# A change to a kernel

A Trainium2 kernel in Tile for eight cores. Each change is traced through the code before it is run; then its result is given, and at the end why.

## The reference

~~~python
import numpy as np
import jax
import jax.numpy as jnp
def _softmax(x, axis=-1):
    return jax.nn.softmax(x, axis=axis)
def _gelu(x):
    return jax.nn.gelu(x, approximate=True)
def _silu(x):
    return jax.nn.silu(x)
def _sigmoid(x):
    return jax.nn.sigmoid(x)
def _layernorm(x, axis=-1, eps=1e-05):
    m = jnp.mean(x, axis=axis, keepdims=True)
    v = jnp.var(x, axis=axis, keepdims=True)
    return (x - m) / jnp.sqrt(v + eps)
def _scatter_add(tgt, idx, src, axis=0):
    return tgt.at[idx].add(src)
def _segment_sum(src, seg, n):
    return jax.ops.segment_sum(src, seg, n)
kernel_name = 'mk_seq_postln_d1_jaxref_r4_360aa1'
def setup_float32(seed: int=0):
    np.random.seed(seed)
    _w = jnp.asarray
    def _L0_attn_setup():
        import math
        import jax, jax.numpy as jnp
        import numpy as np
        EPS_SUM = 1e-07
        EPS_NORM = 1e-12
        def _l2norm(x, axis):
            n = jnp.sqrt(jnp.sum(x * x, axis=axis, keepdims=True))
            return x / jnp.maximum(n, EPS_NORM)
        key = jax.random.key(0)
        ks = jax.random.split(key, 5)
        b, N, C = (4, 1024, 256)
        x = jax.random.normal(ks[0], (b, N, C), dtype=jnp.float32)
        Wqkv = jax.random.normal(ks[1], (C, 3 * C), dtype=jnp.float32) / math.sqrt(C)
        bqkv = jax.random.normal(ks[2], (3 * C,), dtype=jnp.float32) * 0.01
        Wln = jax.random.normal(ks[3], (C, C), dtype=jnp.float32) / math.sqrt(C)
        bln = jax.random.normal(ks[4], (C,), dtype=jnp.float32) * 0.01
        return {'x': x, 'Wqkv': Wqkv, 'bqkv': bqkv, 'Wln': Wln, 'bln': bln}
    _L0_attn_in = _L0_attn_setup()
    def _L0_ffn_setup():
        import jax, jax.numpy as jnp
        import numpy as np
        B, S, D = (4, 1024, 256)
        E, H = (16, 128)
        key = jax.random.key(0)
        k0, k1, k2, k3 = jax.random.split(key, 4)
        std = 1.0 / np.sqrt(D)
        input_tensor = jax.random.normal(k0, (B, S, D), dtype=jnp.float32)
        expert_sel = jax.random.normal(k1, (E, D), dtype=jnp.float32) * std
        keys = jax.random.normal(k2, (E, D, H), dtype=jnp.float32) * std
        values = jax.random.normal(k3, (E, H, D), dtype=jnp.float32) * (1.0 / np.sqrt(E * H))
        return {'input_tensor': input_tensor, 'expert_sel': expert_sel, 'keys': keys, 'values': values}
    _L0_ffn_in = _L0_ffn_setup()
    _d = {'L0_attn_x': _L0_attn_in['x'], 'L0_attn_Wqkv': _L0_attn_in['Wqkv'], 'L0_attn_bqkv': _L0_attn_in['bqkv'], 'L0_attn_Wln': _L0_attn_in['Wln'], 'L0_attn_bln': _L0_attn_in['bln'], 'L0_ffn_expert_sel': _L0_ffn_in['expert_sel'], 'L0_ffn_keys': _L0_ffn_in['keys'], 'L0_ffn_values': _L0_ffn_in['values']}
    _x0 = _d['L0_attn_x']
    _d['L0_attn_x'] = jax.random.normal(jax.random.fold_in(jax.random.key(0), 1), (8, 1024, 256), dtype=_x0.dtype)
    del _x0
    return _d
def reference_float32(L0_attn_x, L0_attn_Wqkv, L0_attn_bqkv, L0_attn_Wln, L0_attn_bln, L0_ffn_expert_sel, L0_ffn_keys, L0_ffn_values):
    def _L0_attn_ref(x, Wqkv, bqkv, Wln, bln):
        import math
        import jax, jax.numpy as jnp
        import numpy as np
        EPS_SUM = 1e-07
        EPS_NORM = 1e-12
        def _l2norm(x, axis):
            n = jnp.sqrt(jnp.sum(x * x, axis=axis, keepdims=True))
            return x / jnp.maximum(n, EPS_NORM)
        b, N, C = x.shape
        qkv = x @ Wqkv + bqkv
        q, k, v = jnp.split(qkv, 3, axis=2)
        q = q - q.mean(axis=2, keepdims=True)
        k = k - k.mean(axis=2, keepdims=True)
        q2 = q * q
        k2 = k * k
        q2 = q2 / (q2.sum(axis=2, keepdims=True) + EPS_SUM)
        q2 = _l2norm(q2, axis=-1)
        k2 = k2 / (k2.sum(axis=2, keepdims=True) + EPS_SUM)
        k2 = _l2norm(k2, axis=-2)
        kv = jnp.einsum('bnc,bnd->bcd', k2, v)
        t2 = jnp.einsum('bnc,bcd->bnd', q2, kv) / math.sqrt(N)
        return (v + t2) @ Wln + bln
    def _L0_ffn_ref(input_tensor, expert_sel, keys, values):
        import jax, jax.numpy as jnp
        import numpy as np
        B, S, D = (4, 1024, 256)
        E, H = (16, 128)
        sel = jax.nn.sigmoid(jnp.einsum('bsd,ed->bse', input_tensor, expert_sel))
        scores = jax.nn.relu(jnp.einsum('bsd,edh->bseh', input_tensor, keys))
        out = jnp.einsum('bseh,ehv,bse->bsv', scores, values, sel)
        return out
    x = L0_attn_x
    x = _layernorm(x + _L0_attn_ref(x, L0_attn_Wqkv, L0_attn_bqkv, L0_attn_Wln, L0_attn_bln), axis=-1)
    x = _layernorm(x + _L0_ffn_ref(x, L0_ffn_expert_sel, L0_ffn_keys, L0_ffn_values), axis=-1)
    return x
_drawn_inputs = setup_float32
def setup_float32(seed=0):
    import zlib
    import numpy as np
    out = dict(_drawn_inputs(seed))
    spreads = {}
    factors = {'L0_attn_bln': 8.0}
    for name, (base, spread) in spreads.items():
        noise = np.random.default_rng([zlib.crc32(name.encode()), seed]).standard_normal(out[name].shape)
        drawn = base * np.exp(spread * noise) if base else spread * noise
        out[name] = jnp.asarray(drawn.astype(out[name].dtype))
    for name, factor in factors.items():
        out[name] = (out[name] * factor).astype(out[name].dtype)
    return out
def setup_inputs():
    return {k: jnp.asarray(v).astype(jnp.bfloat16) for k, v in setup_float32(0).items()}
def reference(**inputs):
    out = reference_float32(**{k: v.astype(jnp.float32) for k, v in inputs.items()})
    return jax.tree.map(lambda v: v.astype(jnp.bfloat16), out)
~~~

## The kernel

This version passes the check below.

~~~python
import concourse.bass as bass
import concourse.tile as tile
from concourse import mybir
from concourse.libnrt import PhysicalAddress, logical_to_physical_core_id
from concourse.replica_groups import get_dma_mask_from_physical
P = 128
N = 1024
C = 256
T = N // P
E = 16
G = 4
PIECES = ((0, 2), (2, 2), (4, 1), (5, 1), (6, 1), (7, 1))
BF = mybir.dt.bfloat16
FP = mybir.dt.float32
ACT = mybir.ActivationFunctionType
ALU = mybir.AluOpType
def input_shard_spec():
    return {"L0_attn_x": (("core_a", "core_b", "hbm"), None, None)}
def _phys(arm, rank):
    base = arm.logical - arm.logical % 8
    return logical_to_physical_core_id(base + rank, arm.node_id_4, trn_type="TRN2")
def kernel(tc, ins, outs):
    nc = tc.nc
    x = ins["L0_attn_x"]
    wqkv = ins["L0_attn_Wqkv"]
    bqkv = ins["L0_attn_bqkv"]
    wln = ins["L0_attn_Wln"]
    bln = ins["L0_attn_bln"]
    esel = ins["L0_ffn_expert_sel"]
    keys = ins["L0_ffn_keys"]
    values = ins["L0_ffn_values"]
    out = outs[0]
    with (
        tc.sbuf_pool(name="cst", bufs=1) as cst,
        tc.sbuf_pool(name="wk", bufs=8) as wk,
        tc.psum_pool(name="pb", bufs=4) as pb,
        tc.tile_pool(name="dr", bufs=1, space=bass.MemoryType.DRAM) as dr,
    ):
        o_sb = [cst.tile([P, n, C], BF, name=f"o{p}") for p, (_, n) in enumerate(PIECES)]
        recv = [cst.tile([P, 7, n * C], BF, name=f"recv{p}") for p, (_, n) in enumerate(PIECES)]
        with tc.manual_schedule():
            _compute(tc, ins, cst, wk, pb, dr, o_sb)
        ov = out[:, :, :].rearrange("r (p t) c -> p r t c", t=T)
        with tc.collective(replica_groups=[list(range(8))], shared_outs=[r[:] for r in recv],
                           sems=len(PIECES)) as cc:
            for arm in tc.SwitchCoreId([mybir.EngineType.Pool, mybir.EngineType.SP]):
                rank = arm.logical % 8
                if rank == 0:
                    me = arm.pa.phys
                    inc = sum(bin(get_dma_mask_from_physical(_phys(arm, r), me)).count("1") for r in range(1, 8))
                    cc.wait_entry_barrier(synchronizes=[r[:] for r in recv])
                    for p, (t0, n) in enumerate(PIECES):
                        nc.sync.dma_start(out=ov[:, 0, t0:t0 + n, :], in_=o_sb[p][:])
                        cc.wait_inc(cc.sems[p], inc, acquire=[recv[p][:]])
                        nc.sync.dma_start(out=ov[:, 1:8, t0:t0 + n, :].rearrange("p r t c -> p r (t c)"),
                                          in_=recv[p][:])
                else:
                    dst = _phys(arm, 0)
                    pa = PhysicalAddress.from_phys(dst, node_id=arm.node_id_4)
                    mask = get_dma_mask_from_physical(arm.pa.phys, dst)
                    for p in range(len(PIECES)):
                        cc.remote_dma(recv[p][:, rank - 1, :], o_sb[p][:].rearrange("p t c -> p (t c)"),
                                      remote_sem=cc.sems[p], pid=pa.pnc, routing_id=pa.rid,
                                      dma_engine_mask=mask)
def _compute(tc, ins, cst, wk, pb, dr, o_sb):
    nc = tc.nc
    x, wqkv, bqkv = ins["L0_attn_x"], ins["L0_attn_Wqkv"], ins["L0_attn_bqkv"]
    wln, bln = ins["L0_attn_Wln"], ins["L0_attn_bln"]
    esel, keys, values = ins["L0_ffn_expert_sel"], ins["L0_ffn_keys"], ins["L0_ffn_values"]
    x_sb = [cst.tile([P, 2, C], BF, name=f"x_sb{g}") for g in range(G)]
    wq_sb = cst.tile([P, 2, C], BF, name="wq_sb")
    wk_sb = cst.tile([P, 2, C], BF, name="wk_sb")
    wv_sb = cst.tile([P, 2, C], BF, name="wv_sb")
    wln_sb = cst.tile([P, 2, C], BF, name="wln_sb")
    brow = cst.tile([P, 512], BF, name="brow")
    browc = cst.tile([P, 512], BF, name="browc")
    bvcol = cst.tile([P, 2], BF, name="bvcol")
    blnb = cst.tile([P, C], BF, name="blnb")
    es_sb = cst.tile([P, C], BF, name="es_sb")
    keys_sb = [cst.tile([P, 4, 2, P], BF, name=f"keys_sb{j}") for j in range(4)]
    val_sb = [cst.tile([P, 4, C], BF, name=f"val_sb{j}") for j in range(4)]
    ident = cst.tile([P, P], BF, name="ident")
    row0 = cst.tile([P, P], BF, name="row0")
    ones = cst.tile([P, 1], BF, name="ones")
    eps5 = cst.tile([P, 1], FP, name="eps5")
    mhalf = cst.tile([P, 2], FP, name="mhalf")
    selp = [cst.tile([P, P], BF, name=f"selp{g}") for g in range(G)]
    dum = cst.tile([P, 2], FP, name="dum")
    warm = cst.tile([P, 512], BF, name="warm")
    nc.gpsimd.memset(ident[:], 0.0)
    nc.gpsimd.affine_select(out=ident[:], in_=ident[:], compare_op=ALU.not_equal, fill=1.0,
                            base=0, pattern=[[-1, P]], channel_multiplier=1)
    nc.vector.memset(warm[:], 0.0)
    nc.vector.memset(eps5[:], 1e-5)
    nc.vector.memset(es_sb[:], 0.0)
    nc.vector.memset(browc[:], 0.0)
    nc.vector.memset(row0[:], 0.0)
    nc.vector.memset(row0[0:1, :], 1.0)
    nc.vector.memset(ones[:], 1.0)
    nc.vector.memset(mhalf[:], -0.5)
    xd = x[0].rearrange("(p t) c -> p t c", t=T)
    wd = wqkv[:, :].rearrange("(p k) n -> p k n", k=2)
    kd = keys[:, :, :].rearrange("e (p k) h -> p e k h", k=2)
    vd = values[:, :, :].rearrange("e h d -> h e d")
    nc.sync.dma_start(out=wk_sb[:], in_=wd[:, :, C:2 * C])
    nc.sync.dma_start(out=x_sb[0][:], in_=xd[:, 0:2, :])
    nc.sync.dma_start(out=brow[0:1, :], in_=bqkv[0:512].rearrange("(o n) -> o n", o=1))
    nc.sync.dma_start(out=x_sb[1][:], in_=xd[:, 2:4, :])
    nc.sync.dma_start(out=wv_sb[:], in_=wd[:, :, 2 * C:3 * C])
    nc.sync.dma_start(out=wln_sb[:], in_=wln[:, :].rearrange("(p k) n -> p k n", k=2))
    nc.sync.dma_start(out=x_sb[2][:], in_=xd[:, 4:6, :])
    nc.sync.dma_start(out=x_sb[3][:], in_=xd[:, 6:8, :])
    nc.sync.dma_start(out=wq_sb[:], in_=wd[:, :, 0:C])
    nc.sync.dma_start(out=es_sb[0:E, :], in_=esel[:, :])
    for j in range(4):
        nc.sync.dma_start(out=keys_sb[j][:], in_=kd[:, 4 * j:4 * j + 4])
    for j in range(4):
        nc.sync.dma_start(out=val_sb[j][:], in_=vd[:, 4 * j:4 * j + 4])
    nc.gpsimd.dma_start(out=bvcol[:], in_=bqkv[512:768].rearrange("(p k) -> p k", k=2))
    nc.gpsimd.dma_start(out=blnb[:], in_=bln[:].rearrange("(o n) -> o n", o=1).to_broadcast([P, C]))
    for g in range(G):
        nc.gpsimd.memset(selp[g][:], 0.0)
    nc.scalar.activation(out=dum[:, 0:1], in_=eps5[:], func=ACT.Sqrt)
    def warmup(n):
        ps = pb.tile([P, 512], FP, name="psw0", tag="acc0", bufs=1)
        for i in range(n):
            nc.tensor.matmul(ps[:], warm[:, 0:P], warm[:], start=True, stop=True)
    junk = cst.tile([P, C], BF, name="junk")
    def wsum(src, name):
        sm = cst.tile([P, 2], FP, name=f"{name}_sum")
        for k in range(2):
            nc.scalar.activation(out=junk[:], in_=src[:, k, :], func=ACT.Identity, accum_out=sm[:, k:k + 1])
        return sm
    def wcenter(dst, src, sm):
        for k in range(2):
            nc.vector.tensor_scalar(out=dst[:, k, :], in0=src[:, k, :], scalar1=sm[:, k:k + 1], scalar2=None,
                                    op0=ALU.subtract)
    def tomean(sm):
        nc.vector.tensor_scalar(out=sm[:], in0=sm[:], scalar1=1.0 / C, scalar2=None, op0=ALU.mult)
    def bsum(g):
        sm = cst.tile([1, 1], FP, name=f"brow_sum{g}")
        nc.vector.reduce_sum(out=sm[:], in_=brow[0:1, g * C:(g + 1) * C], axis=mybir.AxisListType.X)
        return sm
    def bcenter(g, sm):
        sl = slice(g * C, (g + 1) * C)
        nc.vector.tensor_scalar(out=browc[0:1, sl], in0=brow[0:1, sl], scalar1=sm[:], scalar2=None,
                                op0=ALU.subtract)
    wkc = cst.tile([P, 2, C], BF, name="wkc")
    wqc = cst.tile([P, 2, C], BF, name="wqc")
    xT = [cst.tile([P, 2, 512], BF, name=f"xT{h}") for h in range(2)]
    def xtrans(g):
        ps = pb.tile([P, 2, 2 * P], BF, name="psT", tag="tr", bufs=2)
        for i in range(2):
            for k in range(2):
                nc.tensor.transpose(ps[:, k, i * P:(i + 1) * P], x_sb[g][:, i, k::2], ident[:])
        return ps
    def xevac(g, ps, eng):
        dst = xT[g // 2][:, :, (g % 2) * 2 * P:(g % 2 + 1) * 2 * P]
        if eng is nc.scalar:
            nc.scalar.copy(out=dst, in_=ps[:])
        else:
            nc.vector.tensor_copy(out=dst, in_=ps[:])
    def xt(t, k):
        return xT[t // 4][:, k, (t % 4) * P:(t % 4 + 1) * P]
    k2n = cst.tile([P, T, C], BF, name="k2n")
    k4n = cst.tile([P, T, C], BF, name="k4n")
    vb = cst.tile([P, T, C], BF, name="vb")
    xb = cst.tile([P, T, C], FP, name="xb")
    xv = cst.tile([P, T, C], FP, name="xv")
    bvb = cst.tile([P, C], FP, name="bvb")
    wvp = cst.tile([P, 2, C], BF, name="wvp")
    kps, k2s, kss = {}, {}, {}
    def k_mm(g):
        ps = pb.tile([P, 2, C], FP, name="psk", tag="big", bufs=4)
        for i in range(2):
            for k in range(2):
                nc.tensor.matmul(ps[:, i, :], xt(2 * g + i, k), wkc[:, k, :], start=k == 0, stop=False)
            nc.tensor.matmul(ps[:, i, :], row0[:], browc[:, C:2 * C], start=False, stop=True)
        kps[g] = ps
    def k_sq(g):
        k2s[g] = wk.tile([P, 2, C], BF, name="k2", bufs=4)
        kss[g] = wk.tile([P, 2], FP, name="ks", bufs=4)
        for i in range(2):
            nc.scalar.activation(out=k2s[g][:, i, :], in_=kps[g][:, i, :], func=ACT.Square,
                                 accum_out=kss[g][:, i:i + 1])
    def k_beta(g):
        b = kss[g]
        nc.vector.tensor_scalar(out=b[:], in0=b[:], scalar1=1e-7, scalar2=None, op0=ALU.add)
        nc.vector.reciprocal(out=b[:], in_=b[:])
    def k_norm(g):
        for i in range(2):
            nc.vector.tensor_scalar(out=k2n[:, 2 * g + i, :], in0=k2s[g][:, i, :], scalar1=kss[g][:, i:i + 1],
                                    scalar2=None, op0=ALU.mult)
    def k_sq2(g):
        nc.scalar.activation(out=k4n[:, 2 * g:2 * g + 2, :], in_=k2n[:, 2 * g:2 * g + 2, :], func=ACT.Square)
    def xb_add(g):
        nc.gpsimd.tensor_tensor(out=xb[:, 2 * g:2 * g + 2, :], in0=x_sb[g][:],
                                in1=blnb[:].unsqueeze(1).to_broadcast([P, 2, C]), op=ALU.add)
    vps = {}
    def v_mm(g):
        ps = pb.tile([P, 2, C], FP, name="psvv", tag="big", bufs=4)
        for i in range(2):
            for k in range(2):
                nc.tensor.matmul(ps[:, i, :], xt(2 * g + i, k), wvp[:, k, :], start=k == 0, stop=k == 1)
        vps[g] = ps
    def v_ev(g):
        sl = slice(2 * g, 2 * g + 2)
        nc.vector.tensor_tensor(out=vb[:, sl, :], in0=vps[g][:], in1=bvb[:].unsqueeze(1).to_broadcast([P, 2, C]),
                                op=ALU.add)
        nc.gpsimd.tensor_tensor(out=xv[:, sl, :], in0=vb[:, sl, :], in1=xb[:, sl, :], op=ALU.add)
    acc = {}
    def kv_mm(g):
        if g == 0:
            for cb in range(2):
                acc[cb] = pb.tile([P, C], FP, name=f"pskv{cb}", tag=f"acc{cb}", bufs=1)
        for t in (2 * g, 2 * g + 1):
            for cb in range(2):
                nc.tensor.matmul(acc[cb][:], k2n[:, t, cb * P:(cb + 1) * P], vb[:, t, :],
                                 start=t == 0, stop=t == T - 1)
    def ks_mm(g):
        if g == 0:
            acc["s"] = pb.tile([P, 2], FP, name="psks", tag="tr", bufs=2)
        for t in (2 * g, 2 * g + 1):
            for cb in range(2):
                nc.tensor.matmul(acc["s"][:, cb:cb + 1], k4n[:, t, cb * P:(cb + 1) * P], ones[:],
                                 start=t == 0 and cb == 0, stop=t == T - 1 and cb == 1, skip_group_check=True)
    q2T = [cst.tile([P, 2, 512], BF, name=f"q2T{h}") for h in range(2)]
    q4T = [cst.tile([P, 2, 512], BF, name=f"q4T{h}") for h in range(2)]
    bq = cst.tile([P, 2], FP, name="bq")
    qps = {}
    def q_mm(h, cb):
        ps = pb.tile([P, 512], FP, name="psq", tag="big", bufs=4)
        for k in range(2):
            nc.tensor.matmul(ps[:], wqc[:, k, cb * P:(cb + 1) * P], xT[h][:, k, :], start=k == 0, stop=k == 1)
        qps[h, cb] = ps
    def q_sq(h, cb):
        nc.scalar.activation(out=q2T[h][:, cb, :], in_=qps[h, cb][:], func=ACT.Square, bias=bq[:, cb:cb + 1])
    def q_sq2(h, cb):
        nc.vector.tensor_tensor(out=q4T[h][:, cb, :], in0=q2T[h][:, cb, :], in1=q2T[h][:, cb, :], op=ALU.mult)
    alpha = cst.tile([P, T], FP, name="alpha")
    def a_mm(h):
        ps = pb.tile([P, 4], FP, name="ps4", tag="tr", bufs=2)
        for tt in range(4):
            for cb in range(2):
                nc.tensor.matmul(ps[:, tt:tt + 1], q4T[h][:, cb, tt * P:(tt + 1) * P], ones[:],
                                 start=cb == 0, stop=cb == 1)
        return ps
    def a_rec(h):
        a = alpha[:, 4 * h:4 * h + 4]
        nc.vector.tensor_scalar(out=a, in0=a, scalar1=1e-19, scalar2=None, op0=ALU.max)
        nc.vector.reciprocal(out=a, in_=a)
    warmup(5)
    wks = cst.tile([P, 2], FP, name="wk_sum")
    nc.scalar.activation(out=junk[:], in_=wk_sb[:, 0, :], func=ACT.Identity, accum_out=wks[:, 0:1])
    nc.vector.reduce_sum(out=wks[:, 1:2], in_=wk_sb[:, 1, :], axis=mybir.AxisListType.X)
    p0 = xtrans(0)
    xevac(0, p0, nc.scalar)
    bs1 = bsum(1)
    tomean(wks)
    tomean(bs1)
    wcenter(wkc, wk_sb, wks)
    bcenter(1, bs1)
    p1 = xtrans(1)
    xevac(1, p1, nc.vector)
    k_mm(0)
    bs0 = bsum(0)
    tomean(bs0)
    bcenter(0, bs0)
    k_sq(0)
    pst = pb.tile([P, 2, C], BF, name="pst", tag="tr", bufs=2)
    for kj in range(2):
        for ki in range(2):
            nc.tensor.transpose(pst[:, kj, ki * P:(ki + 1) * P], wv_sb[:, ki, kj::2], ident[:])
    wvT = cst.tile([P, 2, C], BF, name="wvT")
    nc.vector.tensor_copy(out=wvT[:], in_=pst[:])
    k_mm(1)
    psw = [pb.tile([P, C], FP, name=f"psw{ki}", tag="big", bufs=4) for ki in range(2)]
    for ki in range(2):
        for kj in range(2):
            nc.tensor.matmul(psw[ki][:], wvT[:, kj, ki * P:(ki + 1) * P], wln_sb[:, kj, :],
                             start=kj == 0, stop=kj == 1)
    nc.vector.tensor_copy(out=wvp[:, 0, :], in_=psw[0][:])
    nc.scalar.copy(out=wvp[:, 1, :], in_=psw[1][:])
    p2 = xtrans(2)
    xevac(2, p2, nc.vector)
    bvrep = cst.tile([P, 2, P], BF, name="bvrep")
    nc.gpsimd.tensor_copy(out=bvrep[:], in_=bvcol[:].unsqueeze(2).to_broadcast([P, 2, P]))
    for g in range(G):
        xb_add(g)
    psv = pb.tile([P, C], FP, name="psv", tag="acc1", bufs=1)
    for kj in range(2):
        nc.tensor.matmul(psv[:], bvrep[:, kj, :], wln_sb[:, kj, :], start=kj == 0, stop=kj == 1)
    nc.vector.tensor_copy(out=bvb[:], in_=psv[:])
    k_sq(1)
    k_beta(0)
    p3 = xtrans(3)
    k_norm(0)
    v_mm(0)
    xevac(3, p3, nc.scalar)
    k_sq2(0)
    wqs = wsum(wq_sb, "wq")
    v_ev(0)
    k_mm(2)
    k_beta(1)
    k_norm(1)
    v_mm(1)
    k_sq(2)
    k_sq2(1)
    k_mm(3)
    kv_mm(0)
    ks_mm(0)
    v_ev(1)
    tomean(wqs)
    wcenter(wqc, wq_sb, wqs)
    v_mm(2)
    k_sq(3)
    psb = pb.tile([P, 2], FP, name="psb", tag="tr", bufs=2)
    for cb in range(2):
        nc.tensor.matmul(psb[:, cb:cb + 1], browc[:, cb * P:(cb + 1) * P], row0[:, 0:1], start=True, stop=True)
    kv_mm(1)
    ks_mm(1)
    k_beta(2)
    nc.vector.tensor_copy(out=bq[:], in_=psb[:])
    k_norm(2)
    k_sq2(2)
    v_ev(2)
    q_mm(0, 0)
    q_sq(0, 0)
    k_beta(3)
    k_norm(3)
    k_sq2(3)
    v_mm(3)
    q_mm(0, 1)
    v_ev(3)
    q_sq2(0, 0)
    kv_mm(2)
    ks_mm(2)
    q_sq(0, 1)
    ks_mm(3)
    gam = cst.tile([P, 2], FP, name="gam")
    nc.scalar.activation(out=gam[:], in_=acc["s"][:], func=ACT.Sqrt)
    q_mm(1, 0)
    q_sq(1, 0)
    q_sq2(0, 1)
    nc.vector.tensor_scalar(out=gam[:], in0=gam[:], scalar1=1e-12, scalar2=32.0, op0=ALU.max, op1=ALU.mult)
    nc.vector.reciprocal(out=gam[:], in_=gam[:])
    q_mm(1, 1)
    pa0 = a_mm(0)
    q_sq(1, 1)
    kv_mm(3)
    q_sq2(1, 0)
    kvs = cst.tile([P, 2, C], BF, name="kvs")
    nc.scalar.activation(out=alpha[:, 0:4], in_=pa0[:], func=ACT.Sqrt)
    nc.scalar.activation(out=kvs[:, 0, :], in_=acc[0][:], func=ACT.Identity, scale=gam[:, 0:1])
    nc.vector.tensor_scalar(out=kvs[:, 1, :], in0=acc[1][:], scalar1=gam[:, 1:2], scalar2=None, op0=ALU.mult)
    a_rec(0)
    q_sq2(1, 1)
    esT = cst.tile([P, 2, P], BF, name="esT")
    pse = pb.tile([P, 2, P], BF, name="pse", tag="tr", bufs=2)
    for k in range(2):
        nc.tensor.transpose(pse[:, k, :], es_sb[:, k::2], ident[:])
    r16 = cst.tile([P, T, C], BF, name="r16")
    rs = cst.tile([P, T], FP, name="rs")
    rT = [cst.tile([P, 2, 2 * P], BF, name=f"rT{g}") for g in range(G)]
    tps, rr, mm = {}, {}, {}
    def t2_mm(g):
        if g == 0:
            tps[g] = [pb.tile([P, C], FP, name=f"pst2{i}", tag="big", bufs=4)[:] for i in range(2)]
        elif g == 1:
            ps = pb.tile([P, 2, C], FP, name="pst2", tag="big", bufs=4)
            tps[g] = [ps[:, i, :] for i in range(2)]
        else:
            ps = pb.tile([P, 2, C], FP, name="pst2a", tag=f"acc{g - 2}", bufs=1)
            tps[g] = [ps[:, i, :] for i in range(2)]
        for i in range(2):
            t = 2 * g + i
            for cb in range(2):
                nc.tensor.matmul(tps[g][i], q2T[t // 4][:, cb, (t % 4) * P:(t % 4 + 1) * P], kvs[:, cb, :],
                                 start=cb == 0, stop=cb == 1)
    def r_add(g):
        rr[g] = [wk.tile([P, C], FP, name="r", bufs=6) for i in range(2)]
        mm[g] = wk.tile([P, 2], FP, name="m", bufs=4)
        for i in range(2):
            t = 2 * g + i
            nc.vector.scalar_tensor_tensor(out=rr[g][i][:], in0=tps[g][i], scalar=alpha[:, t:t + 1],
                                           in1=xv[:, t, :], op0=ALU.mult, op1=ALU.add, accum_out=mm[g][:, i:i + 1])
        nc.vector.tensor_scalar(out=mm[g][:], in0=mm[g][:], scalar1=-1.0 / C, scalar2=None, op0=ALU.mult)
    def r_center(g, engs):
        for i in range(2):
            t = 2 * g + i
            if engs[i] is nc.vector:
                nc.vector.tensor_scalar(out=r16[:, t, :], in0=rr[g][i][:], scalar1=mm[g][:, i:i + 1], scalar2=None,
                                        op0=ALU.add)
            else:
                nc.scalar.activation(out=r16[:, t, :], in_=rr[g][i][:], func=ACT.Identity, bias=mm[g][:, i:i + 1])
    def r_trans(g):
        ps = pb.tile([P, 2, 2 * P], BF, name="psT2", tag="tr", bufs=2)
        for i in range(2):
            for k in range(2):
                nc.tensor.transpose(ps[:, k, i * P:(i + 1) * P], r16[:, 2 * g + i, k::2], ident[:])
        return ps
    def r_stat(g):
        mv = wk.tile([P, 2, 2], FP, name="mv", bufs=4)
        sts = [wk.tile([P, 6], FP, name="st") for i in range(2)]
        for i in range(2):
            nc.vector.bn_stats(out=sts[i][:], in_=r16[:, 2 * g + i, :])
        for i in range(2):
            nc.vector.bn_aggr(out=mv[:, i, :], in_=sts[i][:])
        a = rs[:, 2 * g:2 * g + 2]
        nc.vector.tensor_scalar(out=a, in0=mv[:, :, 1], scalar1=1e-5, scalar2=None, op0=ALU.add)
        nc.gpsimd.tensor_tensor(out=a, in0=a, in1=mhalf[:], op=ALU.pow)
    seld = [dr.tile([E, 2, P], BF, name=f"seld{g}") for g in range(G)]
    selB = [cst.tile([P, E, 2 * P], BF, name=f"selB{g}") for g in range(G)]
    lps, sgs = {}, {}
    def lg_mm(g):
        ps = pb.tile([P, 2, E], FP, name="psl", tag="tr", bufs=2)
        for i in range(2):
            for k in range(2):
                nc.tensor.matmul(ps[:, i, :], rT[g][:, k, i * P:(i + 1) * P], esT[:, k, 0:E],
                                 start=k == 0, stop=k == 1)
        lps[g] = ps
    def lg_sig(g):
        sgs[g] = wk.tile([P, 2, E], FP, name="sg", bufs=4)
        for i in range(2):
            t = 2 * g + i
            nc.scalar.activation(out=sgs[g][:, i, :], in_=lps[g][:, i, :], func=ACT.Sigmoid, scale=rs[:, t:t + 1])
    def lg_mul(g):
        for i in range(2):
            t = 2 * g + i
            nc.vector.tensor_scalar(out=selp[g][:, i:2 * E:2], in0=sgs[g][:, i, :], scalar1=rs[:, t:t + 1],
                                    scalar2=None, op0=ALU.mult)
    def sel_out(g):
        psx = pb.tile([P, P], BF, name="psx", tag="tr", bufs=2)
        nc.tensor.transpose(psx[:], selp[g][:], ident[:])
        selT = wk.tile([2 * E, P], BF, name="selT", bufs=4)
        nc.vector.tensor_copy(out=selT[:], in_=psx[0:2 * E, :])
        nc.sync.dma_start(out=seld[g][:].rearrange("e i n -> (e i) n"), in_=selT[:])
        for j in range(4):
            src = seld[g][4 * j:4 * j + 4].rearrange("(o e) i n -> o e (i n)", o=1)
            nc.sync.dma_start(out=selB[g][:, 4 * j:4 * j + 4, :], in_=src.to_broadcast([P, 4, 2 * P]))
    hs = [cst.tile([P, E, 2 * P], BF, name=f"hs{g}") for g in range(G)]
    def f1(g, j):
        ps = pb.tile([P, 2, 2 * P], FP, name="psf", tag="big", bufs=4)
        for i in range(2):
            e = 2 * j + i
            for k in range(2):
                nc.tensor.matmul(ps[:, i, :], keys_sb[e // 4][:, e % 4, k, :], rT[g][:, k, :],
                                 start=k == 0, stop=k == 1)
        nc.scalar.activation(out=hs[g][:, 2 * j:2 * j + 2, :], in_=ps[:], func=ACT.Relu)
    def gate(g, j):
        sl = slice(2 * j, 2 * j + 2)
        nc.vector.tensor_tensor(out=hs[g][:, sl, :], in0=hs[g][:, sl, :], in1=selB[g][:, sl, :], op=ALU.mult)
    def f2acc(t):
        return pb.tile([P, C], FP, name="pso", tag=f"acc{t % 2}", bufs=1)
    def f2(ps, t, e0, e1):
        g, i = divmod(t, 2)
        for e in range(e0, e1):
            nc.tensor.matmul(ps[:], hs[g][:, e, i * P:(i + 1) * P], val_sb[e // 4][:, e % 4, :],
                             start=e == 0, stop=e == E - 1)
    ln = {}
    def ln_a(ps, t):
        y = wk.tile([P, C], FP, name="y", bufs=4)
        nc.vector.scalar_tensor_tensor(out=y[:], in0=r16[:, t, :], scalar=rs[:, t:t + 1], in1=ps[:],
                                       op0=ALU.mult, op1=ALU.add)
        st = wk.tile([P, 6], FP, name="st2")
        mv = wk.tile([P, 2], FP, name="mv2")
        nc.vector.bn_stats(out=st[:], in_=y[:])
        nc.vector.bn_aggr(out=mv[:], in_=st[:])
        ln[t] = (y, mv)
        if t < 2:
            sd = wk.tile([P, 1], FP, name="sd")
            nc.vector.tensor_scalar(out=sd[:], in0=mv[:, 1:2], scalar1=1e-5, scalar2=None, op0=ALU.add)
            nc.gpsimd.tensor_tensor(out=sd[:], in0=sd[:], in1=mhalf[:, 0:1], op=ALU.pow)
            ln[t] = (y, mv, sd)
    def ln_b(t):
        p = [i for i, (t0, n) in enumerate(PIECES) if t0 <= t < t0 + n][0]
        if t < 2:
            y, mv, sd = ln[t]
        else:
            y, mv = ln[t]
            sd = wk.tile([P, 1], FP, name="sd")
            nc.scalar.activation(out=sd[:], in_=mv[:, 1:2], func=ACT.Sqrt, bias=eps5[:])
            nc.vector.reciprocal(out=sd[:], in_=sd[:])
        nc.vector.tensor_scalar(out=o_sb[p][:, t - PIECES[p][0], :], in0=y[:], scalar1=mv[:, 0:1],
                                scalar2=sd[:], op0=ALU.subtract, op1=ALU.mult)
    DV, AC = nc.vector, nc.scalar
    t2_mm(0)
    r_add(0)
    t2_mm(1)
    pa1 = a_mm(1)
    nc.scalar.copy(out=esT[:], in_=pse[:])
    r_center(0, (DV, DV))
    nc.scalar.activation(out=alpha[:, 4:8], in_=pa1[:], func=ACT.Sqrt)
    nc.scalar.activation(out=dum[:, 1:2], in_=eps5[:], func=ACT.Sigmoid)
    t2_mm(2)
    t2_mm(3)
    for k in range(2):
        p = pb.tile([P, 2 * P], BF, name="psT2", tag="tr", bufs=2)
        for i in range(2):
            nc.tensor.transpose(p[:, i * P:(i + 1) * P], r16[:, i, k::2], ident[:])
        if k:
            nc.scalar.copy(out=rT[0][:, k, :], in_=p[:])
        else:
            nc.vector.tensor_copy(out=rT[0][:, k, :], in_=p[:])
    f1(0, 0)
    r_stat(0)
    f1(0, 1)
    lg_mm(0)
    r_add(1)
    f1(0, 2)
    lg_sig(0)
    r_center(1, (DV, DV))
    lg_mul(0)
    f1(0, 3)
    f1(0, 4)
    f1(0, 5)
    sel_out(0)
    p = r_trans(1)
    nc.vector.tensor_copy(out=rT[1][:], in_=p[:])
    a_rec(1)
    r_stat(1)
    f1(0, 6)
    r_add(2)
    f1(0, 7)
    f1(1, 0)
    lg_mm(1)
    r_center(2, (DV, DV))
    f1(1, 1)
    f1(1, 2)
    lg_sig(1)
    lg_mul(1)
    f1(1, 3)
    f1(1, 4)
    p = r_trans(2)
    nc.vector.tensor_copy(out=rT[2][:], in_=p[:])
    f1(1, 5)
    sel_out(1)
    r_stat(2)
    f1(1, 6)
    f1(1, 7)
    ps0 = f2acc(0)
    for j in range(4):
        f1(2, j)
        if j == 0:
            lg_mm(2)
        gate(0, 2 * j)
        gate(0, 2 * j + 1)
        if j == 2:
            lg_sig(2)
        if j == 3:
            lg_mul(2)
            r_add(3)
        f2(ps0, 0, 4 * j, 4 * j + 4)
    ps1 = f2acc(1)
    f1(2, 4)
    r_center(3, (AC, AC))
    ln_a(ps0, 0)
    f2(ps1, 1, 0, 4)
    f1(2, 5)
    sel_out(2)
    p = r_trans(3)
    nc.scalar.copy(out=rT[3][:], in_=p[:])
    gate(1, 0)
    gate(1, 1)
    ln_b(0)
    f2(ps1, 1, 4, 8)
    f1(2, 6)
    r_stat(3)
    lg_mm(3)
    gate(1, 2)
    gate(1, 3)
    f2(ps1, 1, 8, 12)
    f1(2, 7)
    gate(1, 4)
    gate(1, 5)
    f2(ps1, 1, 12, 16)
    ps0 = f2acc(2)
    f2(ps0, 2, 0, 8)
    ln_a(ps1, 1)
    lg_sig(3)
    nc.scalar.activation(out=dum[:, 0:1], in_=eps5[:], func=ACT.Sqrt)
    gate(1, 6)
    gate(1, 7)
    lg_mul(3)
    sel_out(3)
    ln_b(1)
    f2(ps0, 2, 8, 16)
    for j in range(3):
        gate(2, j)
    ps1 = f2acc(3)
    f2(ps1, 3, 0, E)
    ln_a(ps0, 2)
    for j in range(3, 6):
        gate(2, j)
    ln_b(2)
    for j in range(6, 8):
        gate(2, j)
    ps0 = f2acc(4)
    for j in range(4):
        f1(3, j)
        f2(ps0, 4, 4 * j, 4 * j + 4)
        if j == 0:
            ln_a(ps1, 3)
        if j == 1:
            ln_b(3)
        gate(3, j)
    ps1 = f2acc(5)
    for j in range(4):
        f1(3, 4 + j)
        f2(ps1, 5, 4 * j, 4 * j + 4)
        if j == 0:
            ln_a(ps0, 4)
        if j == 1:
            ln_b(4)
        gate(3, 4 + j)
    for t in (6, 7):
        ps0 = f2acc(t)
        f2(ps0, t, 0, E)
        ln_a(ps1, t - 1)
        ln_b(t - 1)
        ps1 = ps0
    ln_a(ps1, 7)
    ln_b(7)
~~~

## The check

Each version is built for the chip and then run in the instruction-level simulator with its race detector on. The run must end, and the outputs must be finite and agree with the reference within bounds. A version can fail by a data race, a semaphore race, a deadlock, NaN or inf, wrong values, a read of memory that it has not written, or a refusal by the build. The simulator fills memory that was never written with NaN and refuses most reads of bytes that still belong to an earlier tile. Tile gives a tile its slot at its first write; tiles of one tag take their slots in the order in which the code first writes them, while other ready work may be reordered; a deadlock over slots is found when the kernel is built.

## Change 1, to the kernel above

~~~diff
--- before.py
+++ after.py
@@ -98,14 +98,16 @@
     nc.vector.memset(row0[0:1, :], 1.0)
     nc.vector.memset(ones[:], 1.0)
     nc.vector.memset(mhalf[:], -0.5)
+    half = cst.tile([P, 4], FP, name="half")
+    nc.vector.memset(half[:], 0.5)
     xd = x[0].rearrange("(p t) c -> p t c", t=T)
     wd = wqkv[:, :].rearrange("(p k) n -> p k n", k=2)
     kd = keys[:, :, :].rearrange("e (p k) h -> p e k h", k=2)
     vd = values[:, :, :].rearrange("e h d -> h e d")
+    nc.sync.dma_start(out=x_sb[0][:], in_=xd[:, 0:2, :])
     nc.sync.dma_start(out=wk_sb[:], in_=wd[:, :, C:2 * C])
-    nc.sync.dma_start(out=x_sb[0][:], in_=xd[:, 0:2, :])
+    nc.sync.dma_start(out=x_sb[1][:], in_=xd[:, 2:4, :])
     nc.sync.dma_start(out=brow[0:1, :], in_=bqkv[0:512].rearrange("(o n) -> o n", o=1))
-    nc.sync.dma_start(out=x_sb[1][:], in_=xd[:, 2:4, :])
     nc.sync.dma_start(out=wv_sb[:], in_=wd[:, :, 2 * C:3 * C])
     nc.sync.dma_start(out=wln_sb[:], in_=wln[:, :].rearrange("(p k) n -> p k n", k=2))
     nc.sync.dma_start(out=x_sb[2][:], in_=xd[:, 4:6, :])
@@ -171,17 +173,25 @@
     wvp = cst.tile([P, 2, C], BF, name="wvp")
     kps, k2s, kss = {}, {}, {}
     def k_mm(g):
-        ps = pb.tile([P, 2, C], FP, name="psk", tag="big", bufs=4)
+        if g == 0:
+            ps = [pb.tile([P, C], FP, name=f"psk{i}", tag="big", bufs=4)[:] for i in range(2)]
+        else:
+            pk = pb.tile([P, 2, C], FP, name="psk", tag="big", bufs=4)
+            ps = [pk[:, i, :] for i in range(2)]
         for i in range(2):
             for k in range(2):
-                nc.tensor.matmul(ps[:, i, :], xt(2 * g + i, k), wkc[:, k, :], start=k == 0, stop=False)
-            nc.tensor.matmul(ps[:, i, :], row0[:], browc[:, C:2 * C], start=False, stop=True)
+                nc.tensor.matmul(ps[i], xt(2 * g + i, k), wkc[:, k, :], start=k == 0, stop=False)
+            if g:
+                nc.tensor.matmul(ps[i], row0[:], browc[:, C:2 * C], start=False, stop=True)
+        if g == 0:
+            for i in range(2):
+                nc.tensor.matmul(ps[i], row0[:], browc[:, C:2 * C], start=False, stop=True)
         kps[g] = ps
     def k_sq(g):
         k2s[g] = wk.tile([P, 2, C], BF, name="k2", bufs=4)
         kss[g] = wk.tile([P, 2], FP, name="ks", bufs=4)
         for i in range(2):
-            nc.scalar.activation(out=k2s[g][:, i, :], in_=kps[g][:, i, :], func=ACT.Square,
+            nc.scalar.activation(out=k2s[g][:, i, :], in_=kps[g][i], func=ACT.Square,
                                  accum_out=kss[g][:, i:i + 1])
     def k_beta(g):
         b = kss[g]
@@ -249,19 +259,19 @@
         a = alpha[:, 4 * h:4 * h + 4]
         nc.vector.tensor_scalar(out=a, in0=a, scalar1=1e-19, scalar2=None, op0=ALU.max)
         nc.vector.reciprocal(out=a, in_=a)
-    warmup(5)
+    warmup(4)
+    p0 = xtrans(0)
+    xevac(0, p0, nc.vector)
     wks = cst.tile([P, 2], FP, name="wk_sum")
     nc.scalar.activation(out=junk[:], in_=wk_sb[:, 0, :], func=ACT.Identity, accum_out=wks[:, 0:1])
     nc.vector.reduce_sum(out=wks[:, 1:2], in_=wk_sb[:, 1, :], axis=mybir.AxisListType.X)
-    p0 = xtrans(0)
-    xevac(0, p0, nc.scalar)
+    tomean(wks)
+    wcenter(wkc, wk_sb, wks)
+    p1 = xtrans(1)
+    xevac(1, p1, nc.scalar)
     bs1 = bsum(1)
-    tomean(wks)
     tomean(bs1)
-    wcenter(wkc, wk_sb, wks)
     bcenter(1, bs1)
-    p1 = xtrans(1)
-    xevac(1, p1, nc.vector)
     k_mm(0)
     bs0 = bsum(0)
     tomean(bs0)
@@ -336,25 +346,23 @@
     kv_mm(2)
     ks_mm(2)
     q_sq(0, 1)
+    q_mm(1, 0)
     ks_mm(3)
     gam = cst.tile([P, 2], FP, name="gam")
     nc.scalar.activation(out=gam[:], in_=acc["s"][:], func=ACT.Sqrt)
-    q_mm(1, 0)
     q_sq(1, 0)
     q_sq2(0, 1)
     nc.vector.tensor_scalar(out=gam[:], in0=gam[:], scalar1=1e-12, scalar2=32.0, op0=ALU.max, op1=ALU.mult)
     nc.vector.reciprocal(out=gam[:], in_=gam[:])
+    kv_mm(3)
+    pa0 = a_mm(0)
     q_mm(1, 1)
-    pa0 = a_mm(0)
-    q_sq(1, 1)
-    kv_mm(3)
-    q_sq2(1, 0)
     kvs = cst.tile([P, 2, C], BF, name="kvs")
-    nc.scalar.activation(out=alpha[:, 0:4], in_=pa0[:], func=ACT.Sqrt)
     nc.scalar.activation(out=kvs[:, 0, :], in_=acc[0][:], func=ACT.Identity, scale=gam[:, 0:1])
     nc.vector.tensor_scalar(out=kvs[:, 1, :], in0=acc[1][:], scalar1=gam[:, 1:2], scalar2=None, op0=ALU.mult)
+    nc.scalar.activation(out=alpha[:, 0:4], in_=pa0[:], func=ACT.Sqrt)
+    q_sq(1, 1)
     a_rec(0)
-    q_sq2(1, 1)
     esT = cst.tile([P, 2, P], BF, name="esT")
     pse = pb.tile([P, 2, P], BF, name="pse", tag="tr", bufs=2)
     for k in range(2):
@@ -486,13 +494,13 @@
     DV, AC = nc.vector, nc.scalar
     t2_mm(0)
     r_add(0)
+    nc.scalar.copy(out=esT[:], in_=pse[:])
+    nc.scalar.activation(out=dum[:, 1:2], in_=eps5[:], func=ACT.Sigmoid)
     t2_mm(1)
-    pa1 = a_mm(1)
-    nc.scalar.copy(out=esT[:], in_=pse[:])
     r_center(0, (DV, DV))
-    nc.scalar.activation(out=alpha[:, 4:8], in_=pa1[:], func=ACT.Sqrt)
-    nc.scalar.activation(out=dum[:, 1:2], in_=eps5[:], func=ACT.Sigmoid)
     t2_mm(2)
+    q_sq2(1, 0)
+    q_sq2(1, 1)
     t2_mm(3)
     for k in range(2):
         p = pb.tile([P, 2 * P], BF, name="psT2", tag="tr", bufs=2)
@@ -505,6 +513,10 @@
     f1(0, 0)
     r_stat(0)
     f1(0, 1)
+    pa1 = a_mm(1)
+    s4b = cst.tile([P, 4], FP, name="s4b")
+    nc.vector.tensor_copy(out=s4b[:], in_=pa1[:])
+    nc.gpsimd.tensor_tensor(out=alpha[:, 4:8], in0=s4b[:], in1=half[:], op=ALU.pow)
     lg_mm(0)
     r_add(1)
     f1(0, 2)
@@ -535,7 +547,6 @@
     nc.vector.tensor_copy(out=rT[2][:], in_=p[:])
     f1(1, 5)
     sel_out(1)
-    r_stat(2)
     f1(1, 6)
     f1(1, 7)
     ps0 = f2acc(0)
@@ -545,11 +556,13 @@
             lg_mm(2)
         gate(0, 2 * j)
         gate(0, 2 * j + 1)
+        if j == 0:
+            r_stat(2)
         if j == 2:
             lg_sig(2)
         if j == 3:
+            r_add(3)
             lg_mul(2)
-            r_add(3)
         f2(ps0, 0, 4 * j, 4 * j + 4)
     ps1 = f2acc(1)
     f1(2, 4)
@@ -558,12 +571,12 @@
     f2(ps1, 1, 0, 4)
     f1(2, 5)
     sel_out(2)
-    p = r_trans(3)
-    nc.scalar.copy(out=rT[3][:], in_=p[:])
     gate(1, 0)
     gate(1, 1)
     ln_b(0)
     f2(ps1, 1, 4, 8)
+    p = r_trans(3)
+    nc.scalar.copy(out=rT[3][:], in_=p[:])
     f1(2, 6)
     r_stat(3)
     lg_mm(3)
@@ -575,20 +588,20 @@
     gate(1, 5)
     f2(ps1, 1, 12, 16)
     ps0 = f2acc(2)
-    f2(ps0, 2, 0, 8)
+    f2(ps0, 2, 0, E)
     ln_a(ps1, 1)
     lg_sig(3)
     nc.scalar.activation(out=dum[:, 0:1], in_=eps5[:], func=ACT.Sqrt)
     gate(1, 6)
     gate(1, 7)
     lg_mul(3)
-    sel_out(3)
     ln_b(1)
-    f2(ps0, 2, 8, 16)
     for j in range(3):
         gate(2, j)
     ps1 = f2acc(3)
-    f2(ps1, 3, 0, E)
+    f2(ps1, 3, 0, 8)
+    sel_out(3)
+    f2(ps1, 3, 8, E)
     ln_a(ps0, 2)
     for j in range(3, 6):
         gate(2, j)
@@ -603,7 +616,8 @@
             ln_a(ps1, 3)
         if j == 1:
             ln_b(3)
-        gate(3, j)
+        if j > 1:
+            gate(3, j - 2)
     ps1 = f2acc(5)
     for j in range(4):
         f1(3, 4 + j)
@@ -612,12 +626,16 @@
             ln_a(ps0, 4)
         if j == 1:
             ln_b(4)
-        gate(3, 4 + j)
-    for t in (6, 7):
-        ps0 = f2acc(t)
-        f2(ps0, t, 0, E)
-        ln_a(ps1, t - 1)
-        ln_b(t - 1)
-        ps1 = ps0
-    ln_a(ps1, 7)
+        gate(3, 2 + j)
+    gate(3, 6)
+    ln_a(ps1, 5)
+    gate(3, 7)
+    ln_b(5)
+    ps0 = f2acc(6)
+    f2(ps0, 6, 0, E)
+    ln_a(ps0, 6)
+    ln_b(6)
+    ps0 = f2acc(7)
+    f2(ps0, 7, 0, E)
+    ln_a(ps0, 7)
     ln_b(7)
~~~

### Trace

1. The diff, hunk by hunk.
   - Setup: new `half` [P,4] FP, set to 0.5 on the vector engine. The loads of `x_sb[0]`, `wk_sb`, `x_sb[1]` and `brow` change order.
   - `k_mm`/`k_sq`: for g=0, two "big" tiles of [P,C] replace one [P,2,C], and the bias matmuls come last.
   - Head: `warmup(4)`; `xtrans(0)`, the `wk` sums and `xtrans(1)` reorder, and the evacuation engines swap.
   - q phase: `q_mm(1, 0)`, `kv_mm(3)`, `pa0` and `q_mm(1, 1)` reorder; both `q_sq2(1, *)` leave.
   - t2 phase: the `esT` copy moves before `t2_mm(1)`; `q_sq2(1, 0/1)` land after `t2_mm(2)`; `pa1` moves after `f1(0, 1)`, with new `s4b` and a gpsimd pow into `alpha[:, 4:8]`.
   - `r_stat(2)` moves into the j loop; `r_add(3)` and `lg_mul(2)` swap; `r_trans(3)` moves later.
   - f2: `f2(ps0, 2, 0, 8)` becomes `f2(ps0, 2, 0, E)` and `f2(ps0, 2, 8, 16)` goes; `sel_out(3)` moves inside f2 of t=3.
   - Tail: `gate(3, *)` lags by two; t=6 and t=7 are unrolled.

2. `half` and the pow. `nc.vector.memset(half[:], 0.5)` precedes every use. `s4b` is written by `nc.vector.tensor_copy(out=s4b[:], in_=pa1[:])`, so the gpsimd operands are all SBUF; the Trainium skill says in its PSUM page that GpSimd cannot access PSUM, and this copy respects that. The pow gives the square root of a sum of non-negative squares. `a_rec(1)` comes later and before `r_add(2)`, the first reader of columns 4:8. `r_add(1)` reads columns 2 and 3, from `a_rec(0)`. Closed.

3. `k_mm(0)` and the "big" tag, four slots. Is an accumulation group broken by interleaving? The first tile gets k=0 (start) and k=1, the second likewise, then each gets its `row0` matmul with `start=False`. They are two tiles in two banks, so the start in one cannot clear bits in the other. Slots: psk0, psk1, psk(1), psw0 fill four; psw1 needs one freed by `k_sq(0)`, which is written earlier and indexes `kps[g][i]`, now a list of APs for every g. `v_mm(0)` takes the slot of psk1 or one freed by evacuation, and `k_sq(1)` also precedes it. Closed.

4. Head order. `wcenter(wkc, wk_sb, wks)` follows `tomean(wks)`, which follows both sums. `bcenter(1, bs1)` precedes `k_mm(0)`. `xT[0]` gets both halves from `xevac(0)` and `xevac(1)` before `k_mm(0)` and `k_mm(1)`. The load order changes no destination. Closed.

5. q phase. `a_mm(0)` reads `q4T[0]`, whose last writer `q_sq2(0, 1)` stands earlier. `kv_mm(3)` precedes both readers of `acc[0]` and `acc[1]`. `ks_mm(3)` precedes the `gam` read. `q_sq(1, 1)` follows `q_mm(1, 1)`, and `q2T[1]` is complete before `t2_mm(2)`. `q_sq2(1, *)` now precedes `a_mm(1)`, the only reader of `q4T[1]`. Closed.

6. The "tr" tag, two slots. The order is psks, psb, pa0, pse, two psT2, pa1, psl, psx and on. psb is read into `bq` and psks into `gam` before pa0 is written. pa0 is read into `alpha[:, 0:4]` before pse. pse is read by the `esT` copy before psT2, and each psT2 is evacuated in its own trip. pa1 is read into `s4b` before psl. Later, psx(2) is copied within `sel_out(2)`, psT2(3) is copied to `rT[3]`, then `lg_mm(3)` writes psl, read by `lg_sig(3)` before `sel_out(3)`. No cycle forms.

7. `r_stat(2)` at j=0 writes `rs[:, 4:6]` from `r16`, filled by `r_center(2)`. `lg_sig(2)` at j=2 and `lg_mul(2)` at j=3 read it after. `rT[3]` is written before `lg_mm(3)` and `f1(3, 0)`. `r_add(3)` reads the acc1 tile before `f2(ps1, 1, 0, 4)` first writes its successor. Closed.

8. f2 of t=2. `g, i = divmod(2, 2)` gives g=1, i=0, so `f2(ps0, 2, 0, E)` reads `hs[1][:, e, 0:128]` for e=0..15. Which gates of group 1 precede it? `gate(1, 0)` to `gate(1, 5)`, each covering experts 2j and 2j+1, so experts 0..11. Then come the f2 line, `ln_a(ps1, 1)`, `lg_sig(3)`, the Sqrt dummy, and only then `gate(1, 6)` and `gate(1, 7)`, experts 12..15. Before the change the second half, `f2(ps0, 2, 8, 16)`, stood after those gates. Does some dependency make the matmul wait for the gates anyway? Dependencies follow the order of the code: the f2 reads depend on the last earlier writer of experts 12..15, which is the Relu in `f1(1, 6)` and `f1(1, 7)`. The later in-place gate gets a write-after-read edge and waits for the matmul. The accesses are therefore ordered, with ungated data in experts 12..15: no race, and no unwritten bytes.

9. Does this stall? The tensor engine needs only the Relu results; the gates wait for those matmuls, and `lg_mul(3)` and `sel_out(3)` follow. The transpose of `sel_out(3)` sits after `f2(ps1, 3, 0, 8)`, which needs only acc1 freed by `ln_a(ps1, 1)` and gates already queued. No wait closes a loop.

10. Size of the error. The gate multiplies by sigmoid times `rs`. With the residual variance near 2, `rs` is about 0.7 and sigmoid about 0.5, so the gate is about 0.35, and ungated terms are about three times too large. For 512 hidden units of std about 1.4, with `values` std 1/sqrt(2048), about 0.022, the excess is roughly 0.9 × sqrt(256) × 0.022, or 0.3, against a pre-norm y of std near 1. It hits all 128 rows of t=2 on each core, one eighth of the output. bf16 rounding is far smaller.

11. The other gates. t=3 comes after `gate(1, 7)`. t=4 and t=5 come after `gate(2, 7)`. For group 3 the lagged gates run 0 and 1 in the first loop (j=2, 3), 2..5 in the second, then 6 and 7; each follows its `f1(3, j)` and all precede `f2(ps0, 6, 0, E)`. `ln_a(ps1, 5)` frees acc1 before t=7, and `ln_a(ps0, 4)` frees acc0 before t=6. These close.

12. Weighing. The one fault is step 8, certain on every schedule: token tile 2 sums experts 12..15 without their gate. Values stay finite and accesses stay ordered, so the build and race detector have no objection there. The forecast is finite outputs that miss the reference, with only a loose tolerance able to hide an error of about 0.3 in an eighth of the rows.

Verdict before the run: it gives wrong values (chance of passing: 4 in 100).

### Result

The version gave wrong values.

~~~text
AssertionError: relative error 1.037933e-01 > 2e-2
assert 0.10379327904638747 < 0.02
~~~

## Trying a fix

Step 8 found this fault: `f2(ps0, 2, 0, E)` reads `hs[1]` before `gate(1, 6)` and `gate(1, 7)`. Step 10's error of about 0.3 in an eighth of the rows gives 0.3 / sqrt(8), about 0.106, which matches the reported 1.037933e-01 against 2e-2.

~~~diff
--- before.py
+++ after.py
@@ -589,5 +589,5 @@
     f2(ps1, 1, 12, 16)
     ps0 = f2acc(2)
-    f2(ps0, 2, 0, E)
+    f2(ps0, 2, 0, 12)
     ln_a(ps1, 1)
     lg_sig(3)
@@ -595,4 +595,5 @@
     gate(1, 6)
     gate(1, 7)
+    f2(ps0, 2, 12, E)
     lg_mul(3)
     ln_b(1)
~~~

Experts 0 to 11 are gated before the first part and experts 12 to 15 before the second, so token tile 2 sums only gated terms. The start stays at expert 0 and the stop at expert 15, both in one acc0 tile whose first reader is `ln_a(ps0, 2)`. The two gates need only Relu results and `selB[1]`, so no wait closes a loop. No tile or byte is added. The remaining risk is a hidden second numeric slip. Chance of passing: 95 in 100.

The patched version passed the check.

The run confirms that gated reads for experts 12 to 15 clear the failure; the patched version was not run on a chip. The patch cures the fault and gives up the unbroken `f2` of t=2. Placing `gate(1, 6)` and `gate(1, 7)` before an unbroken `f2(ps0, 2, 0, E)` would also give it gated data; that version was not run.

"The two gates need only Relu results and `selB[1]`" holds for data; on the vector queue they also follow `ln_a(ps1, 1)`. The cause's 0.106 assumes a norm ratio, which is not printed.

## Why change 1 failed

Tile orders accesses by the order of the code: a read placed before an in-place write takes the older value, and the write waits for it. Here that older value is the ungated Relu of `f1(1, 6)` and `f1(1, 7)`. The earlier passing kernel was protected because `f2(ps0, 2, 8, 16)` stood after both gates. The same program order would give a chip the same wrong sum.

The trace in hindsight. Step 8 decided it.

One statement is false. Step 9: "The tensor engine needs only the Relu results". That holds for experts 12 to 15; experts 0 to 11 also wait for `gate(1, 0)` to `gate(1, 5)`, and the tile needs acc0 freed by `ln_a(ps0, 0)`. All of these stand earlier in the code, so its conclusion of no closed loop stands.

The first result settles that the run ended finite with no race reported. The pass of the patched version shows that the rest of the change stays within the bound. Step 10's spreads were estimates.

To carry over. When a change merges or moves a consumer that reads a buffer rewritten in place, list which in-place writes stand before it in the code for every index it now reads; Tile orders the accesses as written and will keep a read of the older value.
